# A change to a kernel

A Trainium2 kernel in raw Bass for eight cores. Each change is traced through the code before it is run; then its result is given, and at the end why.

## The inputs

The reference program's inputs, by name, type and shape, before any split over the cores:

~~~text
L0_attn_x: float32 [4, 2048, 2048]
L0_attn_wq: float32 [2048, 2048]
L0_attn_bq: float32 [2048]
L0_attn_wk: float32 [2048, 2048]
L0_attn_bk: float32 [2048]
L0_attn_wv: float32 [2048, 2048]
L0_attn_bv: float32 [2048]
L0_attn_gq: float32 [2048]
L0_attn_gk: float32 [2048]
L0_attn_w_mix: float32 [1, 5]
L0_attn_wo: float32 [2048, 2048]
L0_attn_bo: float32 [2048]
L0_ffn_w1: float32 [5632, 2048]
L0_ffn_w2: float32 [5632, 2048]
L0_ffn_w3: float32 [2048, 5632]
~~~

## The kernel

This version passes the check below. Parts that the changes do not touch are left out, as marked.

~~~python
import math
import numpy as np
import ml_dtypes
import concourse.bass as bass
import concourse.mybir as mybir
from concourse.bass_utils import run_bass_kernel_spmd
from contextlib import ExitStack
F32 = mybir.dt.float32
BF16 = mybir.dt.bfloat16
AX = mybir.AxisListType
ALU = mybir.AluOpType
ACT = mybir.ActivationFunctionType
L = 2048
DM = 2048
H = 16
HD = 128
HID = 5632
# ... lines 18 to 20 left out
EPS_LN = 1e-5
EPS_FFN = 1e-8
# ... lines 23 to 52 left out
NS = len(SEQ_SHIFTS)
DUP = 48
# ... lines 55 to 60 stand in the diff
    for si, s in enumerate(SEQ_SHIFTS):
        for t in range(8):
            use.setdefault(((t - s) // 8, (t - s) % 8), []).append((si, t))
    out = []
    for o in sorted({o for o, _ in use}):
# ... lines 66 to 72 stand in the diff
            out.append((o, tps[base], [use[(o, tp)] for tp in tps[base:base + m]]))
            base += m
    return out
GROUPS = key_groups()
NG = len(GROUPS)
# ... lines 78 to 82 left out
STRIPS = ([(k, st, tuple(range(16)), half) for k, st, half in
# ... lines 84 to 88 left out
NSTRIP = len(STRIPS)
NEWW = [S == 0 or STRIPS[S][:2] != STRIPS[S - 1][:2] for S in range(NSTRIP)]
LASTW = [S == NSTRIP - 1 or NEWW[S + 1] for S in range(NSTRIP)]
CB = []
_c = 0
for _S in range(NSTRIP):
    if NEWW[_S]:
        _b = _c
        _c += len(STRIPS[_S][2])
    CB.append(_b)
NCH = _c
SWAPS = [S for S in range(1, 20) if STRIPS[S][3] != STRIPS[S - 1][3]]
NU = 8 * NSTRIP
# ... lines 102 to 107 left out
DV_N, AC_N, SQ_N = {}, {}, {}
# ... lines 109 to 116 left out
NKQ = len(SQ_N)
# ... lines 118 to 132 left out
    for tb in range(1, 8):
        for q in range(4):
            per.setdefault(tb - 1, []).append(("X", 0, tb, q))
    for tb in range(8):
# ... lines 137 to 149 left out
    for at in sorted(per):
# ... lines 151 to 153 left out
FEED = feed_table()
NF = len(FEED)
# ... lines 156 to 163 left out
PAIRS = [(gi, bi, si, t) for gi, g in enumerate(GROUPS) for bi, prs in enumerate(g[2]) for (si, t) in prs]
NP = len(PAIRS)
# ... lines 166 to 170 left out
    for _i in range(NP):
        if _st >= 1 and not by_dve(_i):
            PROD[(_st, _i)] = len(PROD)
GP = [0]
for _g in GROUPS:
    GP.append(GP[-1] + sum(len(x) for x in _g[2]))
RUNS = []
GR = [0]
# ... lines 179 to 181 left out
        for _i in range(0, len(_bt), 2):
# ... lines 183 to 187 left out
NR = len(RUNS)
assert sum(r[4] for r in RUNS) == NP
# ... lines 190 to 260 left out
PLAN, AV_END = make_plan()
NSLOT = len(PLAN)
SLOT_OF = {s["u"]: v for v, s in enumerate(PLAN) if s["u"] is not None}
SM_SLOT = {}
for _v, _s in enumerate(PLAN):
    for _i in range(*_s["bg"]):
        if BG[_i][0] == "sma":
            SM_SLOT[BG[_i][1]] = _v
TR_N = {}
for _s in PLAN:
# ... lines 271 to 283 stand in the diff
assert _g == GT
S_GAM = max(max(GAM), SM_SLOT[3]) + 1
# ... lines 286 to 301 stand in the diff
                   ap=[[a.ap[0][0], np_]] + [list(d) for d in dims])
def dap(t_ap, off, dims):
    return bass.AP(tensor=t_ap.tensor, offset=off, ap=[list(d) for d in dims])
def build_nc(debug=False):
    nc = bass.Bass("TRN2", target_bir_lowering=False)
    ins = {}
# ... lines 308 to 314 left out
    ]:
        ins[nm] = nc.dram_tensor(nm, shp, F32, kind="ExternalInput").ap()
    y_out = nc.dram_tensor("y", [8, 128, 2048], F32, kind="ExternalOutput").ap()
    k_h = nc.dram_tensor("k_h", [4, 8, NW, 512], F32).ap()
    v_h = nc.dram_tensor("v_h", [4, 8, NW, 512], F32).ap()
    rk_h = nc.dram_tensor("rk_h", [NW, 8], F32).ap()
# ... lines 321 to 326 stand in the diff
    def sb(name, cols, dt=F32, at=None):
        nb = cols * (2 if dt == BF16 else 4)
        if at is None:
            at = o[0]
            o[0] += (nb + 31) // 32 * 32
            assert o[0] <= top, name
        return nc.alloc_sbuf_tensor_at(name, [128, cols], dt, offset=at)
    ident = sb("ident", 128)
    ones = sb("ones", 128)
    wm = sb("wm", 8)
    o_gacc = o[0]
    gacc = sb("gacc", GT)
    gcol = sb("gcol", 4)
    th = sb("th", 8)
    ssq = sb("ssq", 96)
    rr = sb("rr", 24)
    rt = sb("rt", 24)
# ... lines 344 to 346 left out
    lnst = sb("lnst", 8 * 24, at=o_gacc)
    lnmv = sb("lnmv", 16, at=o_gacc + 8 * 24 * 4)
    lnrs = sb("lnrs", 16, at=o_gacc + 8 * 24 * 4 + 64)
# ... lines 350 to 360 stand in the diff
    o_stg = o[0]
# ... lines 362 to 377 stand in the diff
    bank += [pair[:, 0:512], pair[:, 512:1024]]
    def sem(name):
        return es.enter_context(nc.semaphore(name))
# ... lines 381 to 383 left out
    dv_lo = sem("dv_lo")
    pe_u = sem("pe_u")
    pe_w = sem("pe_w")
    dv_ev = sem("dv_ev")
    ac_ev = sem("ac_ev")
    ac_sq = sem("ac_sq")
    dv_q = sem("dv_q")
    k_st = [[sem("k_st%d%d" % (st, b)) for b in range(2)] for st in range(4)]
# ... lines 392 to 398 stand in the diff
    gam_ld = [sem("gam_ld%d" % i) for i in range(GB)]
    x_sp = [sem("x_sp%d" % i) for i in range(8)]
# ... lines 401 to 404 left out
    dv_g = sem("dv_g")
    pe_g = sem("pe_g")
# ... lines 407 to 415 left out
    dv_tr = sem("dv_tr")
    p_ld = [sem("p_ld%d" % i) for i in range(4)]
    x_ld = [sem("x_ld%d" % i) for i in range(2)]
    bo_ld = sem("bo_ld")
    dv_xr = sem("dv_xr")
    dv_bo = sem("dv_bo")
    dv_ln = sem("dv_ln")
    ac_ln = sem("ac_ln")
    dv_x2 = sem("dv_x2")
    fw_ld = [sem("fw_ld%d" % i) for i in range(4)]
# ... lines 426 to 435 stand in the diff
    dv_y = sem("dv_y")
    y_st = sem("y_st")
    def wait_unit(e, u):
        e.wait_ge(pe_w if PU[u][0] == "w" else pe_u, PU[u][1])
    def wait_evac(e, u):
        if u in SQ_N:
            e.wait_ge(ac_sq, SQ_N[u])
        elif u in DV_N:
            e.wait_ge(dv_ev, DV_N[u])
        else:
            e.wait_ge(ac_ev, AC_N[u])
# ... lines 447 to 449 left out
        kind, st, _, half, tb = unit(u)
# ... lines 451 to 457 left out
    def wait_ev(e, u):
# ... lines 459 to 463 left out
            e.wait_ge(s, val)
        if kind in ("K", "Q"):
# ... lines 466 to 471 stand in the diff
        return u % 6 if u < 96 or u >= NL0 else u % 4
    def bank_of(u):
# ... lines 474 to 476 left out
    def cst_ap(i, off=0, dims=None):
        dims = dims or [[1, 512]]
        return ap(cst, i * 512 + off, dims) if i < 4 else ap(sc, 1536 + off, dims)
    def xs_ap(tb, lo, j, n=1):
# ... lines 481 to 488 stand in the diff
    for k in range(NF):
        FEEDS[FEED[k][4]].append(k)
    def piece_dst(k, lo):
        f = FEED[k]
        if f[0] == "W":
# ... lines 494 to 505 stand in the diff
    Q_CNT = {st: 16 * (st + 1) for st in range(4)}
    BV_CNT = {0: 48, 1: 80, 2: 80, 3: 80}
# ... lines 508 to 511 left out
    def _(e):
# ... lines 513 to 517 left out
        def proj(u):
# ... lines 519 to 524 left out
            bk = bank_of(u)
# ... lines 526 to 547 left out
        def tr_ao(st, tb):
# ... lines 549 to 553 left out
            if st < 2:
                k = AO_N[(st, tb)]
                src, off = gam, (k % GB) * 512
                e.wait_ge(ao_ld[k % GB], 16 * (k // GB + 1))
            else:
                src, off = ab[st % 2], tb * 512
# ... lines 560 to 567 left out
        def tr_x2(tb):
            e.wait_ge(dv_x2, tb + 1)
            for ds in range(4):
                n = NTR0 + 4 * tb + ds
# ... lines 572 to 621 stand in the diff
            u = PLAN[v]["u"] if v < NSLOT else None
            if u is not None:
                proj(u)
# ... lines 625 to 648 stand in the diff
        def self_p(val):
            if val > vs["p"]:
                e.wait_ge(dv_p, val)
                vs["p"] = val
        def evac(u):
            kind, st, js, half, tb = unit(u)
            bk = bank_of(u)
# ... lines 656 to 663 left out
            elif kind == "Q":
# ... lines 665 to 680 left out
                for ci in range(1, 5):
                    e.drain(fusable=True)
                    e.scalar_tensor_tensor(qm, ap(pad, 8 - CH_SHIFTS[ci], [[136, 4], [1, 128]]),
                                           wm[:, ci:ci + 1], qm, ALU.mult, ALU.add)
                e.drain(fusable=True)
                e.tensor_tensor(qm, qm, ap(cst, 1536, [[128, 4], [1, 128]]), ALU.mult).then_inc(dv_q, 1)
            elif u >= NL0:
                i = u - NL0
# ... lines 689 to 695 stand in the diff
                e.tensor_tensor(acc_ap(ds, tb), acc_ap(ds, tb), eb, ALU.add).then_inc(dv_xr, 1)
                if tb == 0:
                    e.wait_ge(bo_ld, 16 * (ds + 1))
                e.drain(fusable=True)
                e.tensor_tensor(acc_ap(ds, tb), acc_ap(ds, tb), pad[:, 0:512], ALU.add).then_inc(dv_bo, 1)
        def low(k):
            e.wait_ge(ac_hi, k + 1)
            e.tensor_tensor(piece_dst(k, 1), ap(stg, (k % 4) * 512, [[1, 512]]), piece_dst(k, 0),
                            ALU.subtract).then_inc(dv_lo, 1)
        def tr_low(n, tb, j0):
            e.wait_ge(ac_tr, n + 1)
            e.tensor_tensor(xs_ap(tb, 1, j0, 4), bank[6 + n % 2], xs_ap(tb, 0, j0, 4),
# ... lines 708 to 714 stand in the diff
            if i == 0:
                e.wait_ge(dv_q, 8 * st + 8)
            if i == GR[gi]:
# ... lines 718 to 724 stand in the diff
        last_av = {}
        def attend(st, i):
            gi, bi, si, t = PAIRS[i]
# ... lines 728 to 740 left out
            if (st, i) in PROD:
                k = PROD[(st, i)]
                e.wait_ge(ac_pr, k + 1)
                dst = ap(ab[st % 2], t * 512, [[1, 512]])
                e.tensor_tensor(dst, dst, bank[4 + k % 2], ALU.add).then_inc(dv_p, 1)
                return
# ... lines 747 to 753 stand in the diff
        def rmix():
# ... lines 755 to 757 left out
            e.drain(fusable=True)
# ... lines 759 to 766 left out
        def soft_a(st):
# ... lines 768 to 773 left out
            e.drain(fusable=True)
            e.tensor_tensor(s2, s2, ap(mx, 0, [[1, 32], [0, 16]]), ALU.subtract).then_inc(dv_sm, 1)
        def soft_b(st):
            s2 = ap(sc, st * 512, [[16, 32], [1, 16]])
            e.wait_ge(ac_ex, st + 1)
            e.drain(fusable=True)
            e.tensor_reduce(mx[:, 0:32], s2, AX.X, ALU.add)
            e.drain(fusable=True)
# ... lines 782 to 838 stand in the diff
        for v in range(NSLOT + 3):
            pu = PLAN[v - 1]["u"] if 1 <= v <= NSLOT else None
            u = PLAN[v]["u"] if v < NSLOT else None
# ... lines 842 to 855 stand in the diff
            tb = v - (NSLOT - 8) - 3
# ... lines 857 to 859 left out
            if u is not None:
                for k in FEEDS[u]:
# ... lines 862 to 868 stand in the diff
                e.wait_ge(ac_sq, NKQ)
                e.tensor_reduce(rt[:, 0:24], ap(ssq, 0, [[4, 24], [1, 4]]), AX.X, ALU.add)
                e.drain(fusable=True)
                e.tensor_scalar(rt[:, 0:24], rt[:, 0:24], 1.0 / DM, EPS_RMS, ALU.mult, ALU.add)
                e.drain(fusable=True)
# ... lines 874 to 880 stand in the diff
                    if kind == "sc":
# ... lines 882 to 884 left out
                    elif kind == "rmix":
                        e.wait_ge(dv_s, 4 * NR)
                        rmix()
                    elif kind == "sma":
# ... lines 889 to 918 stand in the diff
            kind, st, js, half, tb = unit(u)
            bk = bank_of(u)
            eb = ap(ev, (u % 2) * 512, [[1, 512]])
            if kind in ("K", "Q"):
                e.wait_ge(dv_ev, DV_N[u])
# ... lines 924 to 931 left out
            elif u < NL0:
# ... lines 933 to 936 left out
                if kind == "V":
                    dst = dap(v_h, ((st * 8 + tb) * NW + DUP + half * 128) * 512, [[512, 128], [1, 512]])
# ... lines 939 to 942 left out
                else:
                    dst = dap(p_h, (st * 8 + tb) * 65536, [[512, 128], [1, 512]])
                    e.dma_start(out=dst, in_=eb).then_inc(p_st[tb % 2], 16)
        def high(k):
# ... lines 947 to 955 left out
            e.activation(piece_dst(k, 0), ap(stg, (k % 4) * 512, [[1, 512]]), ACT.Copy).then_inc(ac_hi, 1)
        def tr_high(n, tb, j0):
# ... lines 958 to 960 left out
            e.activation(xs_ap(tb, 0, j0, 4), bank[6 + n % 2], ACT.Copy).then_inc(ac_tr, 1)
        def product(st, i):
# ... lines 963 to 976 stand in the diff
            e.wait_ge(ready, tb + 1)
            e.activation(rs_t[:, 2 * tb + 1:2 * tb + 2], rs_t[:, 2 * tb:2 * tb + 1], ACT.Sqrt).then_inc(done, 1)
        for k in FEEDS[-1]:
            high(k)
        for v in range(NSLOT + 3):
# ... lines 982 to 1015 left out
            for g in GAM.get(v, []):
# ... lines 1017 to 1036 stand in the diff
    def _(e):
        for kvi in range(8):
            st = kvi % 4
            src = k_h if kvi < 4 else v_h
            for b in range(2):
                e.wait_ge((k_st if kvi < 4 else v_st)[st][b], 192)
# ... lines 1043 to 1056 stand in the diff
            f = FEED[k]
            if k >= 4:
                e.wait_ge(dv_lo, k - 3)
            if f[0] == "W":
                kind, st, js, _ = STRIPS[f[1]]
                w = ins[{"K": "wk", "Q": "wq", "V": "wv"}.get(kind, "wo")]
                src = dap(w, (st * 16 + js[f[2]]) * 65536, [[512, 128], [1, 512]])
            else:
                src = dap(ins["xT"], (f[1] * 8 + f[2]) * 262144 + f[3] * 512, [[2048, 128], [1, 512]])
# ... lines 1066 to 1091 left out
        def xres(i):
            u = NL0 + i
            ds, tb = unit(u)[1], unit(u)[4]
            if i >= 2:
                e.wait_ge(dv_xr, i - 1)
            e.dma_start(out=ap(ev, (u % 2) * 512, [[1, 512]]),
                        in_=dap(ins["xn"], tb * 262144 + ds * 512, [[2048, 128], [1, 512]])).then_inc(x_ld[u % 2], 16)
        def bo_in(ds):
            if ds >= 1:
# ... lines 1101 to 1112 stand in the diff
        e.dma_start(out=ones[:], in_=ins["cones"]).then_inc(c_ld, 16)
        e.dma_start(out=wm[:, 0:5], in_=dap(ins["wmix"], 0, [[0, 128], [1, 5]])).then_inc(c_ld, 16)
        for t_, nm in ((1, "bq"), (2, "gq"), (3, "gk")):
            tile_in(t_, nm, 0)
        tile_in(0, "bk", 0)
        tile_in(4, "bk", 1)
# ... lines 1119 to 1123 left out
        for v in range(NSLOT):
# ... lines 1125 to 1148 left out
                    tile_in(0, "bk", 2)
# ... lines 1150 to 1155 left out
                    tile_in(4, "bk", 3)
# ... lines 1157 to 1171 left out
            if u == NL0:
                for b in range(2):
                    e.wait_ge(p_st[b], 16 * (NL0 - NQ0) // 2)
# ... lines 1175 to 1182 stand in the diff
            for k in (FEEDS[u] if u >= NL0 else ()):
                if k + 4 < NF:
                    piece(k + 4)
            if u == S_SSQ + 1:
                e.wait_ge(dv_q, 32)
                e.wait_ge(dv_ev, NKQ)
# ... lines 1189 to 1191 left out
                for i, of in enumerate(OFFS):
                    e.dma_start(out=ap(rkg, i * 8, [[1, 8]]),
                                in_=dap(rk_h, row_of(of) * 8, [[8, 128], [1, 8]])).then_inc(rk_ld, 16)
            if u >= NL0:
                i = u - NL0
                if i == 12:
                    e.wait_ge(dv_g, 2)
                    for f in range(4):
                        fw_in(f)
                if i + 2 < 32:
# ... lines 1202 to 1213 stand in the diff
def st_next(u):
    return STRIPS[u // 8 + 1][1] if u // 8 + 1 < NSTRIP else None
# ... lines 1216 to 1268 left out
~~~

## The check

Each version is built for the chip and then run in the instruction-level simulator with its race detector on. The run must end, and the outputs must be finite and agree with the reference within bounds. A version can fail by a data race, a semaphore race, a deadlock, NaN or inf, wrong values, a read of memory that it has not written, or a refusal by the build. The simulator fills memory that was never written with NaN and refuses most reads of bytes that still belong to an earlier tile.

## Change 1, to the kernel above

~~~diff
--- before.py
+++ after.py
@@ -55,6 +55,7 @@
 NW = DUP + 256
 NST = 4
 RW = 22
+KVN, KVB = 6, 2
 PARTS = [(0, 1), (2, 3)]
 def key_groups():
     use = {}
@@ -66,7 +67,7 @@
         tps = sorted(tp for oo, tp in use if oo == o)
         n = len(tps)
         assert tps == list(range(tps[0], tps[0] + n))
-        k = -(-n // 4)
+        k = -(-n // KVB)
         base = 0
         for i in range(k):
             m = (n - base + (k - i) - 1) // (k - i)
@@ -271,13 +272,13 @@
     for _k in _s["tr"]:
         TR_N[_k] = len(TR_N)
 NTR0 = len(TR_N)
-GT = 528
+GT = 176
 GB = 4
 GAM = {}
 _g = 0
-for _v in range(2, NSLOT - 34):
+for _v in range(8, NSLOT - 34):
     _busy = PLAN[_v]["u"] is not None and sum(1 for f in FEED if f[4] == PLAN[_v]["u"]) >= 8
-    for _i in range(0 if _busy else 4):
+    for _i in range(0 if _busy else 2):
         if _g < GT:
             GAM.setdefault(_v, []).append(_g)
             _g += 1
@@ -286,16 +287,25 @@
 TR_BEFORE = sum(len(_s["tr"]) for _s in PLAN[:S_GAM])
 AO = [k for _s in PLAN for k in _s["tr"] if k[0] < 2]
 AO_N = {k: i for i, k in enumerate(AO)}
-FW = [(w, 0, h) for w in (0, 1) for h in (0, 1)]
-for _c in range(44):
-    if _c + 1 < 44:
-        FW += [(w, _c + 1, h) for w in (0, 1) for h in (0, 1)]
-    if _c >= 1:
-        FW += [(2, _c - 1, h) for h in (0, 1)]
-FW += [(2, 43, h) for h in (0, 1)]
+NC = 44
+FIRST = [(0, 0), (1, 0), (0, 1), (1, 1)] + [(g, hf) for g in range(2, 2 * NC) for hf in range(2)]
+N1 = {k: i for i, k in enumerate(FIRST)}
+PASSES = [(hf, ds) for hf in range(2) for ds in range(4)]
+NB = len(PASSES) * (NC // 2)
+FW = ([(w, c, h) for w in (0, 1) for c in range(NC) for h in range(2)]
+      + [(2, m, i) for i in range(len(PASSES)) for m in range(NC // 2)])
+FW_N = {f: i for i, f in enumerate(FW)}
+NF1 = 4 * NC
 PROD_AT = {k: p for p, k in PROD.items()}
-FW_N = {f: i for i, f in enumerate(FW)}
-GC = 4
+G2T = 176
+G2_W2, G2_W3 = (0, 38), (38, 84)
+G2 = {}
+for _w, (_a, _b) in enumerate((G2_W2, G2_W3)):
+    for _i in range(88):
+        G2.setdefault(_a + (_b - _a) * _i // 88, []).append(88 * _w + _i)
+G2_RED = {41: 1, 84: 2}
+G2_THR = {42: 1, 86: 2}
+HR = 48
 def ap(t, off, dims, p0=0, np_=128):
     a = t.ap()
     return bass.AP(tensor=a.tensor, offset=a.offset + p0 * a.ap[0][0] + off,
@@ -321,6 +331,9 @@
     xs_h = nc.dram_tensor("xs_h", [2, 8, 128, 4096], BF16).ap()
     ao_h = nc.dram_tensor("ao_h", [2, 128, 4096], F32).ap()
     p_h = nc.dram_tensor("p_h", [4, 8, 128, 512], F32).ap()
+    r_h = nc.dram_tensor("r_h", [8, 128, 2048], F32).ap()
+    sg_h = nc.dram_tensor("sg_h", [NC, 128, 1024], F32).ap()
+    hd_h = nc.dram_tensor("hd_h", [2, NC, 128, 1024], BF16).ap()
     base = (nc._sbuf_addr_for_side("left") + 63) // 64 * 64
     top = nc._sbuf_addr_for_side("right")
     o = [base]
@@ -350,11 +363,16 @@
     lnst2 = sb("lnst2", 8 * 24, at=o_gacc + 1024)
     lnmv2 = sb("lnmv2", 16, at=o_gacc + 1024 + 768)
     lnrs2 = sb("lnrs2", 16, at=o_gacc + 1024 + 768 + 64)
+    gacc2 = sb("gacc2", G2T)
+    o_xs = o[0]
     xs = sb("xs", 32768, BF16)
+    o_sc = o[0]
+    sc = sb("sc", 2048)
+    gam = sb("gam", 2048)
     o_acc = o[0]
     acc = sb("acc", 16384)
     ab = [sb("ab0", 4096, at=o_acc), sb("ab1", 4096, at=o_acc + 49152)]
-    kv = sb("kv", 6144, at=o_acc + 16384)
+    kv = sb("kv", KVN * KVB * 512, at=o_acc + 16384)
     cst = sb("cst", 2048, at=o_acc + 40960)
     o_w = o[0]
     ws = sb("ws", RW * 1024, BF16)
@@ -362,16 +380,19 @@
     stg = sb("stg", 2048)
     ev = sb("ev", 1024)
     pad = sb("pad", 544)
-    o_sc = o[0]
-    sc = sb("sc", 2048)
-    gam = sb("gam", 2048)
-    fw = sb("fw", 4096, at=o_sc)
-    q12 = [sb("q12_%d" % i, 2048, BF16, at=o_w + 2048 * s) for i, s in enumerate((10, 12, 16, 18))]
+    assert o_sc == o_xs + 65536 and o_stg == o_w + RW * 2048
+    fw0 = sb("fw0", 4096, at=o_sc)
+    fw = sb("fw", 4096, at=o_w + 2048 * 16)
+    q12 = [sb("q12_%d" % i, 2048, BF16, at=o_w + 2048 * s) for i, s in enumerate((10, 12, 0))]
+    q3 = [sb("q3_%d" % i, 1024, BF16, at=o_w + 2048 * s) for i, s in enumerate((8, 9, 0, 1))]
     qa = sb("qa", 1024, BF16, at=o_w + 2048 * 14)
-    sig = [sb("sig0", 512, at=o_w + 2048 * 15), pad]
-    sth = [sb("sth%d" % i, 2048, BF16, at=o_w + 4096 * i) for i in range(5)]
-    assert o_stg == o_w + RW * 2048
-    q3 = [sb("q3_%d" % i, 2048, BF16, at=o_w + 2048 * 20 + 4096 * i) for i in range(4)]
+    sg = [sb("sg%d" % i, 1024, at=o_w + 2048 * (2 + 2 * i)) for i in range(3)]
+    hst = [sb("hst%d" % i, 2048, BF16, at=o_stg + 4096 + 4096 * i) for i in range(2)]
+    gam2 = sb("gam2", 4096, at=o_acc + 49152)
+    hid = [sb("hid%d" % i, 1024, BF16, at=o_acc + 49152 + 2048 * i if i < 8 else o_xs + 2048 * (i - 8))
+           for i in range(HR)]
+    row = [sb("row%d" % i, 2048, at=at) for i, at in enumerate(
+        [o_acc + 8192 * i for i in range(6)] + [o_w + 2048 * 4, o_w + 2048 * 10])]
     es = ExitStack()
     bank = [es.enter_context(nc.psum_tensor("bank%d" % i, [128, 512], F32))[:] for i in range(6)]
     pair = es.enter_context(nc.psum_tensor("pair", [128, 1024], F32))
@@ -392,7 +413,7 @@
     v_st = [[sem("v_st%d%d" % (st, b)) for b in range(2)] for st in range(4)]
     p_st = [sem("p_st%d" % b) for b in range(2)]
     cst_ld = [sem("cst_ld%d" % i) for i in range(5)]
-    kv_ld = [sem("kv_ld%d" % i) for i in range(3)]
+    kv_ld = [sem("kv_ld%d" % i) for i in range(KVN)]
     dv_s = sem("dv_s")
     ac_pr = sem("ac_pr")
     dv_p = sem("dv_p")
@@ -426,10 +447,19 @@
     dv_fq = sem("dv_fq")
     pe_g1 = sem("pe_g1")
     ac_sg = sem("ac_sg")
+    sg_st = [sem("sg_st%d" % i) for i in range(3)]
+    sg_ld = [sem("sg_ld%d" % i) for i in range(3)]
     dv_mu = sem("dv_mu")
     ac_sh = sem("ac_sh")
     dv_sl = sem("dv_sl")
+    hd_st = [sem("hd_st%d" % i) for i in range(2)]
+    hd_ld = [sem("hd_ld%d" % i) for i in range(8)]
+    g2_ld = [sem("g2_ld%d" % i) for i in range(4)]
+    ac_g2 = sem("ac_g2")
+    rh_st = sem("rh_st")
+    rw_ld = [sem("rw_ld%d" % i) for i in range(8)]
     pe_g2 = sem("pe_g2")
+    pe_o = sem("pe_o")
     dv_ad = sem("dv_ad")
     dv_l2 = sem("dv_l2")
     ac_l2 = sem("ac_l2")
@@ -466,6 +496,11 @@
             e.wait_ge(ac_sq, SQ_N[u - 2])
         if kind == "Q":
             e.wait_ge(dv_q, q_count(u - 2))
+    def wait_g2(e, i, c):
+        if c < NC - 1:
+            e.wait_ge(pe_g2, (NC - 1) * i + c + 1)
+        else:
+            e.wait_ge(pe_o, 4 * i + 4)
     def q_count(u):
         return 8 * unit(u)[1] + unit(u)[4] + 1
     def bank_no(u):
@@ -481,8 +516,10 @@
         return ap(xs, tb * 4096 + lo * 2048 + j * 128, [[1, 128 * n]])
     def w_ap(ci, lo):
         return ap(ws, ((ci + 10 - NCH) % RW) * 1024 + lo * 512, [[1, 512]])
+    def acc_row(tb):
+        return (2 * (tb % 4) + tb // 4) * 2048
     def acc_ap(ds, tb):
-        return ap(acc, ds * 4096 + tb * 512, [[1, 512]])
+        return ap(acc, acc_row(tb) + ds * 512, [[1, 512]])
     def feeds_of(u):
         return [k for k in range(NF) if FEED[k][4] == u]
     FEEDS = {u: [] for u in range(-1, NU)}
@@ -494,12 +531,12 @@
             return w_ap(CB[f[1]] + f[2], lo)
         return xs_ap(f[2], lo, 4 * f[3], 4)
     KV_CNT = {}
-    kvn = [0, 0, 0]
+    kvn = [0] * KVN
     for kvi in range(8):
         for gi, g in enumerate(GROUPS):
             r = kvi * NG + gi
-            kvn[r % 3] += 16
-            KV_CNT[r] = kvn[r % 3]
+            kvn[r % KVN] += 16
+            KV_CNT[r] = kvn[r % KVN]
     K_CST = {S: (0 if STRIPS[S][1] % 2 == 0 else 4) for S in range(12) if STRIPS[S][0] == "K"}
     Q_S = [S_OF[("Q", st, 0)] for st in range(4)]
     K_CNT = {0: (0, 16), 1: (4, 16), 2: (0, 32), 3: (4, 32)}
@@ -572,50 +609,50 @@
                 e.wait_ge(dv_tr, n - 1)
                 for h in range(4):
                     m = e.transpose(bank[6 + n % 2][:, h * 128:(h + 1) * 128],
-                                    ap(acc, ds * 4096 + tb * 512 + h * 128, [[1, 128]]), ident[:])
+                                    ap(acc, acc_row(tb) + ds * 512 + h * 128, [[1, 128]]), ident[:])
                 m.then_inc(pe_tr, 1)
-        XB = (2, 3)
-        YB = (4, 5)
-        def first(c, q):
-            w, hf = q % 2, q // 2
-            bk = bank[(YB if w else XB)[hf]]
-            if c == 0:
-                if w == 0:
-                    e.wait_ge(dv_tr, NTR0 + 16 + 16 * hf)
-                wait_evac(e, NU - 6 + ((YB if w else XB)[hf] - (NU - 6) % 6) % 6)
-            elif w == 0:
-                e.wait_ge(ac_sg, 2 * (c - 1) + hf + 1)
+        XB = (2, 3, 4, 5)
+        def first(g, hf):
+            w, c, n = g // NC, g % NC, N1[(g, hf)]
+            b = XB[n % 4]
+            bk = bank[b]
+            if n < 4:
+                e.wait_ge(dv_tr, NTR0 + 16 + 16 * hf)
+                wait_evac(e, NU - 6 + (b - (NU - 6) % 6) % 6)
+            elif n - 4 < 2 * NC:
+                e.wait_ge(ac_sg, n - 3)
             else:
-                e.wait_ge(dv_mu, 2 * (c - 1) + hf + 1)
+                e.wait_ge(dv_mu, n - 3 - 2 * NC)
             for j in range(16):
                 if hf == 0 and j % 8 == 0:
                     e.wait_ge(dv_fq, FW_N[(w, c, j // 8)] + 1)
-                qw = ap(q12[(2 * c + w) % 4], j * 128, [[1, 128]])
+                qw = ap(q12[g % 3], j * 128, [[1, 128]])
                 e.matmul(bk, qw, ap(xs, hf * 16384 + j * 128, [[4096, 4], [1, 128]]),
                          start=(j == 0), stop=False)
                 m = e.matmul(bk, qw, ap(xs, hf * 16384 + 2048 + j * 128, [[4096, 4], [1, 128]]),
                              start=False, stop=(j == 15))
             m.then_inc(pe_g1, 1)
-        G2 = (0, 1, 6, 7)
-        def second(g):
-            e.wait_ge(dv_fq, FW_N[(2, GC * g + GC - 1, 1)] + 1)
-            for tb in range(8):
-                if tb % 4 == 0:
-                    e.wait_ge(dv_sl, 2 * (GC * g + GC - 1) + tb // 4 + 1)
-                for ds in range(4):
-                    n = g * 32 + tb * 4 + ds
-                    bk = bank[G2[n % 4]]
-                    if n >= 4:
-                        e.wait_ge(dv_ad, n - 3)
-                    elif n == 0:
-                        e.wait_ge(dv_ev, NKQ + 32)
-                        e.wait_ge(dv_tr, NTR0 + 32)
-                    for i in range(GC):
-                        c = GC * g + i
-                        e.matmul(bk, ap(sth[c % 5], tb * 128, [[1, 128]]),
-                                 ap(q3[c % 4], ds * 512, [[1, 512]]), start=(i == 0), stop=False)
-                        m = e.matmul(bk, ap(sth[c % 5], 1024 + tb * 128, [[1, 128]]),
-                                     ap(q3[c % 4], ds * 512, [[1, 512]]), start=False, stop=(i == GC - 1))
+        def second(i):
+            hf, ds = PASSES[i]
+            for c in range(NC):
+                if c % 2 == 0:
+                    e.wait_ge(dv_fq, FW_N[(2, c // 2, i)] + 1)
+                if ds == 0:
+                    n = NC * hf + c
+                    e.wait_ge(hd_ld[n % 8], 16 * (n // 8 + 1))
+                for t in range(4):
+                    if c == 0 and i >= 2:
+                        e.wait_ge(dv_ad, 4 * (i - 2) + t + 1)
+                    elif c == 0 and i == 1 and t == 0:
+                        e.wait_ge(dv_mu, 2 * NC)
+                    bk = bank[((0, 1, 6, 7), (2, 3, 4, 5))[i % 2][t]]
+                    hd = hid[(NC * hf + c) % HR]
+                    qw = ap(q3[(NC // 2 * i + c // 2) % 4], (c % 2) * 512, [[1, 512]])
+                    e.matmul(bk, ap(hd, t * 256, [[1, 128]]), qw, start=(c == 0), stop=False)
+                    m = e.matmul(bk, ap(hd, t * 256 + 128, [[1, 128]]), qw, start=False, stop=(c == NC - 1))
+                    if c == NC - 1:
+                        m.then_inc(pe_o, 1)
+                if c < NC - 1:
                     m.then_inc(pe_g2, 1)
         e.wait_ge(c_ld, 48)
         for v in range(NSLOT + 2):
@@ -625,24 +662,29 @@
             if v == NSLOT:
                 first(0, 0)
             if v == NSLOT + 1:
-                first(0, 1)
+                first(1, 0)
             if v == S_GAM:
                 e.wait_ge(dv_g, 1)
                 if TR_BEFORE:
                     e.wait_ge(dv_tr, TR_BEFORE)
-                e.matmul(bank[6][:, 0:3], ones[:], gcol[:, 0:3], start=True, stop=True).then_inc(pe_g, 1)
+                e.matmul(bank[6][:, 0:1], ones[:], gcol[:, 0:1], start=True, stop=True).then_inc(pe_g, 1)
             if v < NSLOT:
                 for st, tb in PLAN[v]["tr"]:
                     tr_ao(st, tb)
             tb = v - (NSLOT - 8) - 2
             if 0 <= tb < 8:
                 tr_x2(tb)
-        for c in range(44):
-            for q in range(2 if c == 0 else 0, 4):
-                first(c, q)
-            if c % GC == 0 and c > 0:
-                second(c // GC - 1)
-        second(44 // GC - 1)
+        first(0, 1)
+        first(1, 1)
+        for g in range(2, 2 * NC):
+            first(g, 0)
+            first(g, 1)
+            if g in G2_RED:
+                w = G2_RED[g]
+                e.wait_ge(dv_g, 2 * w + 1)
+                e.matmul(bank[6][:, 0:1], ones[:], gcol[:, w:w + 1], start=True, stop=True).then_inc(pe_g, 1)
+        for i in range(len(PASSES)):
+            second(i)
     @bl.vector
     def _(e):
         vs = {"p": 0}
@@ -689,7 +731,7 @@
                 ds = st
                 wait_unit(e, u)
                 if tb == 0:
-                    e.wait_ge(p_ld[ds], 16)
+                    e.wait_ge(p_ld[ds], 32)
                 e.tensor_tensor(acc_ap(ds, tb), bk, acc_ap(ds, tb), ALU.add).then_inc(dv_ev, 1)
                 e.wait_ge(x_ld[u % 2], 16 * (i // 2 + 1))
                 e.drain(fusable=True)
@@ -708,7 +750,7 @@
                             ALU.subtract).then_inc(dv_tr, 1)
         def kv_wait(kvi, gi):
             r = kvi * NG + gi
-            e.wait_ge(kv_ld[r % 3], KV_CNT[r])
+            e.wait_ge(kv_ld[r % KVN], KV_CNT[r])
         def score(st, i):
             gi, b0, si, t0, n = RUNS[i]
             r = st * NG + gi
@@ -718,7 +760,7 @@
                 kv_wait(st, gi)
             e.drain(fusable=True)
             e.tensor_tensor(pair[:, 0:512 * n], ap(ab[st % 2], t0 * 512, [[1, 512 * n]]),
-                            ap(kv, (r % 3) * 2048 + b0 * 512, [[1, 512 * n]]), ALU.mult)
+                            ap(kv, (r % KVN) * KVB * 512 + b0 * 512, [[1, 512 * n]]), ALU.mult)
             e.drain(fusable=True)
             e.tensor_reduce(ap(sc, st * 512 + t0 * 64 + si, [[64, n], [16, 4]]),
                             ap(pair, 0, [[512, n], [128, 4], [1, 128]]), AX.X, ALU.add).then_inc(dv_s, 1)
@@ -747,7 +789,7 @@
             for h in range(4):
                 dst = ap(ab[st % 2], t * 512 + h * 128, [[1, 128]])
                 m = e.scalar_tensor_tensor(
-                    dst, ap(kv, (r % 3) * 2048 + bi * 512 + h * 128, [[1, 128]]),
+                    dst, ap(kv, (r % KVN) * KVB * 512 + bi * 512 + h * 128, [[1, 128]]),
                     ap(sc, st * 512 + (t * 4 + h) * 16 + si, [[1, 1]]),
                     ap(cst, st * 512 + h * 128, [[1, 128]]) if fresh else dst, ALU.mult, ALU.add)
             m.then_inc(dv_p, 1)
@@ -782,57 +824,78 @@
             e.reciprocal(mx[:, 0:32], mx[:, 0:32])
             e.drain(fusable=True)
             e.tensor_tensor(s2, s2, ap(mx, 0, [[1, 32], [0, 16]]), ALU.mult).then_inc(dv_sb, 1)
-        def stats(tb, st_t, mv_t, rs_t, done):
+        def finish_stats(tb, st_t, mv_t, rs_t, done):
+            e.drain(fusable=True)
+            e.bn_aggr(mv_t[:, 2 * tb:2 * tb + 2], st_t[:, tb * 24:tb * 24 + 24])
+            e.drain(fusable=True)
+            e.tensor_scalar(rs_t[:, 2 * tb:2 * tb + 1], mv_t[:, 2 * tb + 1:2 * tb + 2], EPS_LN, None, ALU.add)
+            e.drain(fusable=True)
+            e.reciprocal(rs_t[:, 2 * tb:2 * tb + 1], rs_t[:, 2 * tb:2 * tb + 1]).then_inc(done, 1)
+        def stats(tb):
             e.drain(fusable=True)
             for ds in range(4):
-                e.bn_stats(st_t[:, tb * 24 + ds * 6: tb * 24 + ds * 6 + 6], acc_ap(ds, tb))
-            e.drain(fusable=True)
-            e.bn_aggr(mv_t[:, 2 * tb:2 * tb + 2], st_t[:, tb * 24:tb * 24 + 24])
-            e.drain(fusable=True)
-            e.tensor_scalar(rs_t[:, 2 * tb:2 * tb + 1], mv_t[:, 2 * tb + 1:2 * tb + 2], EPS_LN, None, ALU.add)
-            e.drain(fusable=True)
-            e.reciprocal(rs_t[:, 2 * tb:2 * tb + 1], rs_t[:, 2 * tb:2 * tb + 1]).then_inc(done, 1)
-        def norm(tb, mv_t, rs_t, ready, done):
+                e.bn_stats(lnst[:, tb * 24 + ds * 6: tb * 24 + ds * 6 + 6], acc_ap(ds, tb))
+            finish_stats(tb, lnst, lnmv, lnrs, dv_ln)
+        def norm(tb, rows, mv_t, rs_t, ready, done):
             e.wait_ge(ready, tb + 1)
-            a4 = ap(acc, tb * 512, [[4096, 4], [1, 512]])
-            e.drain(fusable=True)
-            e.tensor_scalar(a4, a4, mv_t[:, 2 * tb:2 * tb + 1], rs_t[:, 2 * tb + 1:2 * tb + 2],
+            e.drain(fusable=True)
+            e.tensor_scalar(rows, rows, mv_t[:, 2 * tb:2 * tb + 1], rs_t[:, 2 * tb + 1:2 * tb + 2],
                             ALU.subtract, ALU.mult).then_inc(done, 1)
+        def threshold(w):
+            e.wait_ge(pe_g, w + 1)
+            e.tensor_scalar(gcol[:, w:w + 1], bank[6][:, 0:1], 1.0 / (HID * DM), EPS_FFN, ALU.mult, ALU.add)
+            e.drain(fusable=True)
+            e.tensor_scalar(th[:, w:w + 1], gcol[:, w:w + 1], 0.5, None, ALU.mult)
+            e.tensor_scalar(th[:, 4 + w:5 + w], gcol[:, w:w + 1], -0.5, None, ALU.mult).then_inc(dv_g, 1)
         def quant(f):
-            w, c, h = FW[f]
-            dst = ap((q12[(2 * c + w) % 4] if w < 2 else q3[c % 4]), h * 1024, [[1, 1024]])
-            src = ap(fw, (f % 4) * 1024, [[1, 1024]])
+            w, a, b = FW[f]
             e.wait_ge(fw_ld[f % 4], 16 * (f // 4 + 1))
-            if w < 2 and c >= 2:
-                e.wait_ge(pe_g1, 4 * (c - 1))
-            if w == 2 and c >= 4:
-                e.wait_ge(pe_g2, 32 * (c // 4))
+            if w < 2:
+                g = NC * w + a
+                dst = ap(q12[g % 3], b * 1024, [[1, 1024]])
+                if g == 2 and b == 0:
+                    e.wait_ge(pe_w, CB[NSTRIP - 1])
+                elif g >= 3 and b == 0:
+                    e.wait_ge(pe_g1, N1[(g - 3, 1)] + 1)
+            else:
+                k = NC // 2 * b + a
+                dst = q3[k % 4][:]
+                if k == 2:
+                    e.wait_ge(pe_g1, N1[(2 * NC - 2, 1)] + 1)
+                elif k >= 4:
+                    wait_g2(e, (k - 4) // (NC // 2), 2 * ((k - 4) % (NC // 2)) + 1)
             if f == 0:
                 e.wait_ge(pe_w, CB[NSTRIP - 2])
-            if w == 0 and c == 1 and h == 0:
-                e.wait_ge(pe_w, NCH)
-            if w == 2 and c == 0 and h == 0:
-                e.wait_ge(dv_xr, 32)
+            src = ap(fw0 if f < 4 else fw, (f % 4) * 1024, [[1, 1024]])
             e.drain(fusable=True)
             e.tensor_scalar(qa[:], src, th[:, 4 + w:5 + w], None, ALU.is_lt)
             e.drain(fusable=True)
             e.scalar_tensor_tensor(dst, src, th[:, w:w + 1], qa[:], ALU.is_gt, ALU.subtract).then_inc(dv_fq, 1)
-        def gate(c, hf):
-            e.wait_ge(ac_sg, 2 * c + hf + 1)
-            e.wait_ge(pe_g1, 4 * c + 2 * hf + 2)
-            e.tensor_tensor(sig[hf][:, 0:512], sig[hf][:, 0:512], bank[(4, 5)[hf]], ALU.mult).then_inc(dv_mu, 1)
-        def hid_low(c, hf):
+        def gate(g, hf):
+            c = g - NC
+            if hf == 0:
+                e.wait_ge(sg_ld[c % 3], 16 * (c // 3 + 1))
+            n = N1[(g, hf)]
+            e.wait_ge(pe_g1, n + 1)
+            s_ = ap(sg[c % 3], hf * 512, [[1, 512]])
+            e.tensor_tensor(s_, s_, bank[(2, 3, 4, 5)[n % 4]], ALU.mult).then_inc(dv_mu, 1)
+        def hid_low(g, hf):
+            c = g - NC
             e.wait_ge(ac_sh, 2 * c + hf + 1)
-            e.tensor_tensor(ap(sth[c % 5], 1024 + hf * 512, [[1, 512]]), sig[hf][:, 0:512],
-                            ap(sth[c % 5], hf * 512, [[1, 512]]), ALU.subtract).then_inc(dv_sl, 1)
-        def add2(g, tb):
-            for ds in range(4):
-                n = g * 32 + tb * 4 + ds
-                e.wait_ge(pe_g2, n + 1)
-                if n >= 1:
-                    e.wait_ge(dv_ad, n)
-                e.tensor_tensor(acc_ap(ds, tb), bank[(0, 1, 6, 7)[n % 4]], acc_ap(ds, tb),
-                                ALU.add).then_inc(dv_ad, 1)
+            e.tensor_tensor(ap(hst[c % 2], hf * 1024 + 128, [[256, 4], [1, 128]]), ap(sg[c % 3], hf * 512, [[128, 4], [1, 128]]),
+                            ap(hst[c % 2], hf * 1024, [[256, 4], [1, 128]]), ALU.subtract).then_inc(dv_sl, 1)
+        def add_row(i, t):
+            hf, ds = PASSES[i]
+            tb = 4 * hf + t
+            e.wait_ge(pe_o, 4 * i + t + 1)
+            if ds == 0:
+                e.wait_ge(rw_ld[tb], 16)
+            r_ = ap(row[tb], ds * 512, [[1, 512]])
+            e.tensor_tensor(r_, r_, bank[((0, 1, 6, 7), (2, 3, 4, 5))[i % 2][t]], ALU.add).then_inc(dv_ad, 1)
+            e.drain(fusable=True)
+            e.bn_stats(lnst2[:, tb * 24 + ds * 6: tb * 24 + ds * 6 + 6], r_)
+            if ds == 3:
+                finish_stats(tb, lnst2, lnmv2, lnrs2, dv_l2)
         e.wait_ge(c_ld, 48)
         for k in FEEDS[-1]:
             low(k)
@@ -842,14 +905,10 @@
             if pu is not None:
                 evac(pu)
             if v == S_GAM + 1:
-                e.wait_ge(pe_g, 1)
-                e.tensor_scalar(gcol[:, 0:3], bank[6][:, 0:3], 1.0 / (HID * DM), EPS_FFN, ALU.mult, ALU.add)
-                e.drain(fusable=True)
-                e.tensor_scalar(th[:, 0:3], gcol[:, 0:3], 0.5, None, ALU.mult)
-                e.tensor_scalar(th[:, 4:7], gcol[:, 0:3], -0.5, None, ALU.mult).then_inc(dv_g, 1)
+                threshold(0)
             tb = v - (NSLOT - 8) - 2
             if 0 <= tb < 8:
-                norm(tb, lnmv, lnrs, ac_ln, dv_x2)
+                norm(tb, ap(acc, acc_row(tb), [[1, 2048]]), lnmv, lnrs, ac_ln, dv_x2)
             if 1 <= v <= NSLOT:
                 for st, tb in PLAN[v - 1]["tr"]:
                     tr_low(TR_N[(st, tb)], tb, 4 * st)
@@ -862,7 +921,7 @@
                     low(k)
             tb = v - (NSLOT - 8) - 1
             if 0 <= tb < 8:
-                stats(tb, lnst, lnmv, lnrs, dv_ln)
+                stats(tb)
             if u is not None and NSLOT - 16 + 2 <= v < NSLOT - 16 + 6:
                 quant(v - (NSLOT - 16 + 2))
             if v == S_SSQ:
@@ -874,7 +933,7 @@
                 e.reciprocal(rt[:, 0:24], rt[:, 0:24]).then_inc(dv_r, 1)
             if v == S_GAM:
                 e.wait_ge(ac_g, GT)
-                e.tensor_reduce(gcol[:, 0:3], ap(gacc, 0, [[176, 3], [1, 176]]), AX.X, ALU.add).then_inc(dv_g, 1)
+                e.tensor_reduce(gcol[:, 0:1], gacc[:, 0:GT], AX.X, ALU.add).then_inc(dv_g, 1)
             if v < NSLOT:
                 for b in range(*PLAN[v]["bg"]):
                     kind, st, i, _ = BG[b]
@@ -889,30 +948,31 @@
                         soft_a(st)
                     elif kind == "smb":
                         soft_b(st)
-        for c in range(44):
-            if c + 1 < 44:
-                for w in (0, 1):
-                    for h in (0, 1):
-                        quant(FW_N[(w, c + 1, h)])
-            gate(c, 0)
-            if c >= 1:
-                quant(FW_N[(2, c - 1, 0)])
-            hid_low(c, 0)
-            if c >= 1:
-                quant(FW_N[(2, c - 1, 1)])
-            gate(c, 1)
-            hid_low(c, 1)
-            if c % GC == 0 and c > 0:
-                for tb in range(8):
-                    add2(c // GC - 1, tb)
-        quant(FW_N[(2, 43, 0)])
-        quant(FW_N[(2, 43, 1)])
-        for tb in range(8):
-            add2(10, tb)
-            stats(tb, lnst2, lnmv2, lnrs2, dv_l2)
-            if tb >= 1:
-                norm(tb - 1, lnmv2, lnrs2, ac_l2, dv_y)
-        norm(7, lnmv2, lnrs2, ac_l2, dv_y)
+        for g in range(2 * NC):
+            if g in G2_RED:
+                w = G2_RED[g]
+                e.wait_ge(ac_g2, 88 * w)
+                e.tensor_reduce(gcol[:, w:w + 1], gacc2[:, 88 * w - 88:88 * w], AX.X, ALU.add).then_inc(dv_g, 1)
+            if g in G2_THR:
+                threshold(G2_THR[g])
+            quant(2 * g + 4)
+            quant(2 * g + 5)
+            if g >= NC:
+                for hf in range(2):
+                    gate(g, hf)
+                    hid_low(g, hf)
+        for k in range(4, NB):
+            quant(NF1 + k)
+            i, m = k // (NC // 2), k % (NC // 2)
+            if i >= 1 and 4 <= m < 8:
+                add_row(i - 1, m - 4)
+            if i == 4 and 5 <= m < 9:
+                norm(m - 5, row[m - 5][:], lnmv2, lnrs2, ac_l2, dv_y)
+        for t in range(4):
+            add_row(7, t)
+            if t >= 1:
+                norm(3 + t, row[3 + t][:], lnmv2, lnrs2, ac_l2, dv_y)
+        norm(7, row[7][:], lnmv2, lnrs2, ac_l2, dv_y)
     @bl.scalar
     def _(e):
         def unit_work(u):
@@ -963,14 +1023,14 @@
             gi, bi, si, t = PAIRS[i]
             k = PROD[(st, i)]
             r = (4 + st) * NG + gi
-            e.wait_ge(kv_ld[r % 3], KV_CNT[r])
+            e.wait_ge(kv_ld[r % KVN], KV_CNT[r])
             e.wait_ge(dv_sb, st + 1)
             if k >= 2:
                 kst, ki = PROD_AT[k - 2]
                 e.wait_ge(dv_p, kst * NP + ki + 1)
             for h in range(4):
                 m = e.activation(bank[4 + k % 2][:, h * 128:(h + 1) * 128],
-                                 ap(kv, (r % 3) * 2048 + bi * 512 + h * 128, [[1, 128]]), ACT.Copy,
+                                 ap(kv, (r % KVN) * KVB * 512 + bi * 512 + h * 128, [[1, 128]]), ACT.Copy,
                                  scale=ap(sc, st * 512 + (t * 4 + h) * 16 + si, [[1, 1]]))
             m.then_inc(ac_pr, 1)
         def root(tb, rs_t, ready, done):
@@ -1017,20 +1077,38 @@
                 e.wait_ge(gam_ld[g % GB], 16 * (g // GB + 1))
                 gt = ap(gam, (g % GB) * 512, [[1, 512]])
                 e.activation(gt, gt, ACT.Abs, accum_out=gacc[:, g:g + 1]).then_inc(ac_g, 1)
-        for c in range(44):
-            for hf in range(2):
-                e.wait_ge(pe_g1, 4 * c + 2 * hf + 1)
-                if c >= 1:
-                    e.wait_ge(dv_sl, 2 * (c - 1) + hf + 1)
-                elif hf == 0:
-                    e.wait_ge(pe_w, NCH)
-                    e.wait_ge(dv_bo, 32)
-                e.activation(sig[hf][:, 0:512], bank[(2, 3)[hf]], ACT.Sigmoid).then_inc(ac_sg, 1)
-                e.wait_ge(dv_mu, 2 * c + hf + 1)
-                if c >= 5:
-                    e.wait_ge(pe_g2, 32 * ((c - 5) // GC + 1))
-                e.activation(ap(sth[c % 5], hf * 512, [[1, 512]]), sig[hf][:, 0:512],
-                             ACT.Copy).then_inc(ac_sh, 1)
+        def sigmoid(g, hf):
+            n = N1[(g, hf)]
+            e.wait_ge(pe_g1, n + 1)
+            if n == 0:
+                e.wait_ge(pe_w, NCH)
+            if hf == 0 and g >= 3:
+                e.wait_ge(sg_st[g % 3], 16 * (g // 3))
+            e.activation(ap(sg[g % 3], hf * 512, [[1, 512]]), bank[(2, 3, 4, 5)[n % 4]],
+                         ACT.Sigmoid).then_inc(ac_sg, 1)
+            if hf == 1:
+                e.wait_ge(ac_sg, n + 1)
+                e.dma_start(out=dap(sg_h, g * 131072, [[1024, 128], [1, 1024]]),
+                            in_=sg[g % 3][:]).then_inc(sg_st[g % 3], 16)
+        for g in range(2 * NC):
+            if g == 0:
+                for k in range(4):
+                    sigmoid(*FIRST[k])
+            elif 2 <= g < NC:
+                sigmoid(g, 0)
+                sigmoid(g, 1)
+            elif g >= NC:
+                c = g - NC
+                for hf in range(2):
+                    e.wait_ge(dv_mu, 2 * c + hf + 1)
+                    if hf == 0 and c >= 2:
+                        e.wait_ge(hd_st[c % 2], 32 * (c // 2))
+                    e.activation(ap(hst[c % 2], hf * 1024, [[256, 4], [1, 128]]),
+                                 ap(sg[c % 3], hf * 512, [[128, 4], [1, 128]]), ACT.Copy).then_inc(ac_sh, 1)
+            for i in G2.get(g, []):
+                e.wait_ge(g2_ld[i % 4], 16 * (i // 4 + 1))
+                gt = ap(gam2, (i % 4) * 1024, [[1, 1024]])
+                e.activation(gt, gt, ACT.Abs, accum_out=gacc2[:, i:i + 1]).then_inc(ac_g2, 1)
         for tb in range(8):
             root(tb, lnrs2, dv_l2, ac_l2)
     @bl.gpsimd
@@ -1043,14 +1121,15 @@
             for gi, (of, tp0, blocks) in enumerate(GROUPS):
                 r = kvi * NG + gi
                 nb = len(blocks)
-                if r >= 3:
-                    if r - 3 < 4 * NG:
-                        e.wait_ge(dv_s, ((r - 3) // NG) * NR + GR[(r - 3) % NG + 1])
+                if r >= KVN:
+                    b = r - KVN
+                    if b < 4 * NG:
+                        e.wait_ge(dv_s, (b // NG) * NR + GR[b % NG + 1])
                     else:
-                        e.wait_ge(dv_p, ((r - 3) // NG - 4) * NP + GP[(r - 3) % NG + 1])
-                e.dma_start(out=ap(kv, (r % 3) * 2048, [[512, nb], [1, 512]]),
+                        e.wait_ge(dv_p, (b // NG - 4) * NP + GP[b % NG + 1])
+                e.dma_start(out=ap(kv, (r % KVN) * KVB * 512, [[512, nb], [1, 512]]),
                             in_=dap(src, ((st * 8 + tp0) * NW + row_of(of)) * 512,
-                                    [[512, 128], [NW * 512, nb], [1, 512]])).then_inc(kv_ld[r % 3], 16)
+                                    [[512, 128], [NW * 512, nb], [1, 512]])).then_inc(kv_ld[r % KVN], 16)
     @bl.sync
     def _(e):
         def piece(k):
@@ -1101,12 +1180,60 @@
                 e.wait_ge(dv_bo, 8 * ds)
             e.dma_start(out=pad[:, 0:512], in_=dap(ins["bo"], ds * 512, [[0, 128], [1, 512]])).then_inc(bo_ld, 16)
         def fw_in(f):
-            w, c, h = FW[f]
-            if f >= 4:
+            w, a, b = FW[f]
+            if f == 4:
+                e.wait_ge(pe_w, CB[NSTRIP - 1])
+                e.wait_ge(dv_lo, NF)
+            elif f >= 8:
                 e.wait_ge(dv_fq, f - 3)
-            e.dma_start(out=ap(fw, (f % 4) * 1024, [[1, 1024]]),
-                        in_=dap(ins[("w1", "w2", "w3")[w]], c * 262144 + h * 1024,
-                                [[2048, 128], [1, 1024]])).then_inc(fw_ld[f % 4], 16)
+            if w < 2:
+                src = dap(ins[("w1", "w2")[w]], a * 262144 + b * 1024, [[2048, 128], [1, 1024]])
+                dst = ap(fw0 if f < 4 else fw, (f % 4) * 1024, [[1, 1024]])
+            else:
+                src = dap(ins["w3"], 2 * a * 262144 + PASSES[b][1] * 512, [[2048, 128], [262144, 2], [1, 512]])
+                dst = ap(fw, (f % 4) * 1024, [[512, 2], [1, 512]])
+            e.dma_start(out=dst, in_=src).then_inc(fw_ld[f % 4], 16)
+        def r_out(tb):
+            e.wait_ge(dv_x2, tb + 1)
+            e.dma_start(out=dap(r_h, tb * 262144, [[2048, 128], [1, 2048]]),
+                        in_=ap(acc, acc_row(tb), [[1, 2048]])).then_inc(rh_st, 16)
+        def g2_in(i):
+            if i == 0:
+                e.wait_ge(rh_st, 128)
+                e.wait_ge(dv_tr, NTR0 + 32)
+            if i >= 4:
+                e.wait_ge(ac_g2, i - 3)
+            e.dma_start(out=ap(gam2, (i % 4) * 1024, [[1, 1024]]),
+                        in_=dap(ins[("w2", "w3")[i // 88]], (i % 88) // 2 * 262144 + (i % 2) * 1024,
+                                [[2048, 128], [1, 1024]])).then_inc(g2_ld[i % 4], 16)
+        def sg_in(c):
+            e.wait_ge(sg_st[c % 3], 16 * ((NC - 1 - c % 3) // 3 + 1))
+            if c >= 3:
+                e.wait_ge(dv_sl, 2 * (c - 3) + 2)
+            e.dma_start(out=sg[c % 3][:], in_=dap(sg_h, c * 131072, [[1024, 128], [1, 1024]])).then_inc(sg_ld[c % 3], 16)
+        def hd_out(c):
+            e.wait_ge(dv_sl, 2 * c + 2)
+            for hf in range(2):
+                e.dma_start(out=dap(hd_h, (hf * NC + c) * 131072, [[1024, 128], [1, 1024]]),
+                            in_=ap(hst[c % 2], hf * 1024, [[1, 1024]])).then_inc(hd_st[c % 2], 16)
+        def hd_in(n):
+            hf, c = n // NC, n % NC
+            if n < NC:
+                e.wait_ge(hd_st[c % 2], 32 * (c // 2 + 1))
+            if n == 0:
+                e.wait_ge(ac_g2, G2T)
+            elif n == 8:
+                e.wait_ge(pe_g1, len(FIRST))
+            elif n >= HR:
+                wait_g2(e, 3, n - HR)
+            if n >= 8:
+                e.wait_ge(hd_ld[n % 8], 16 * (n // 8))
+            e.dma_start(out=hid[n % HR][:], in_=dap(hd_h, n * 131072, [[1024, 128], [1, 1024]])).then_inc(hd_ld[n % 8], 16)
+        def row_in(tb):
+            e.dma_start(out=row[tb][:], in_=dap(r_h, tb * 262144, [[2048, 128], [1, 2048]])).then_inc(rw_ld[tb], 16)
+        def y_out_(tb):
+            e.wait_ge(dv_y, tb + 1)
+            e.dma_start(out=dap(y_out, tb * 262144, [[2048, 128], [1, 2048]]), in_=row[tb][:]).then_inc(y_st, 16)
         for k in range(4):
             piece(k)
         e.dma_start(out=ident[:], in_=ins["cid"]).then_inc(c_ld, 16)
@@ -1175,8 +1302,10 @@
                 e.wait_ge(dv_p, 4 * NP)
                 e.wait_ge(pe_tr, NTR0)
                 for ds in range(4):
-                    e.dma_start(out=ap(acc, ds * 4096, [[512, 8], [1, 512]]),
-                                in_=dap(p_h, ds * 524288, [[512, 128], [65536, 8], [1, 512]])).then_inc(p_ld[ds], 16)
+                    for hf in range(2):
+                        e.dma_start(out=ap(acc, hf * 2048 + ds * 512, [[4096, 4], [1, 512]]),
+                                    in_=dap(p_h, ds * 524288 + hf * 262144,
+                                            [[512, 128], [65536, 4], [1, 512]])).then_inc(p_ld[ds], 16)
                 bo_in(0)
                 xres(0)
                 xres(1)
@@ -1202,12 +1331,50 @@
                     xres(i + 2)
                 if tb == 7 and st_next(u) is not None:
                     bo_in(st_next(u))
-        for f in range(4, len(FW)):
+        for f in range(4, 8):
             fw_in(f)
         for tb in range(8):
-            e.wait_ge(dv_y, tb + 1)
-            e.dma_start(out=dap(y_out, tb * 262144, [[2048, 128], [512, 4], [1, 512]]),
-                        in_=ap(acc, tb * 512, [[4096, 4], [1, 512]])).then_inc(y_st, 16)
+            r_out(tb)
+        for i in range(4):
+            g2_in(i)
+        for g in range(2 * NC):
+            for f in (2 * g + 8, 2 * g + 9):
+                fw_in(f)
+            for i in G2.get(g, []):
+                if i + 4 < G2T:
+                    g2_in(i + 4)
+            if g == NC - 1:
+                for c in range(2):
+                    sg_in(c)
+            if g >= NC:
+                c = g - NC
+                if c >= 1:
+                    hd_out(c - 1)
+                if c + 2 < NC:
+                    sg_in(c + 2)
+            if g >= 85:
+                for n in range(3 * (g - 85), min(3 * (g - 84), 8)):
+                    hd_in(n)
+        hd_out(NC - 1)
+        e.wait_ge(pe_g1, len(FIRST))
+        nh = 8
+        for k in range(NB):
+            if k + 8 < NB:
+                fw_in(NF1 + k + 8)
+            while nh < min(HR, 16 + 3 * k):
+                hd_in(nh)
+                nh += 1
+            if 12 <= k < 20:
+                row_in(k - 12)
+            if k >= 3 * (NC // 2) + 8:
+                while nh < min(2 * NC, HR + 2 * (k - 3 * (NC // 2) - 8) + 2):
+                    hd_in(nh)
+                    nh += 1
+            if 4 * (NC // 2) + 12 <= k < 4 * (NC // 2) + 16:
+                y_out_(k - 4 * (NC // 2) - 12)
+        assert nh == 2 * NC
+        for tb in range(4, 8):
+            y_out_(tb)
         e.wait_ge(y_st, 128)
     blk.__exit__(None, None, None)
     return nc
~~~

### Trace

1. Hunks in order.
 - KVN, KVB = 6, 2: kv ring of six slots of two blocks; `key_groups` splits by 2.
 - GT 528→176; GAM starts at slot 8, two per slot; reduction over one matrix only.
 - New FIRST/N1/PASSES/FW tables and G2 schedule (w2, w3 magnitudes taken later).
 - DRAM r_h, sg_h, hd_h.
 - SBUF: gacc2 new; sc, gam moved behind xs; fw0, fw, q12, q3, sg, hst, gam2, hid, row as overlays.
 - Semaphores: six kv_ld, sg_st/ld, hd_st/ld, g2_ld, ac_g2, rh_st, rw_ld, pe_o.
 - acc layout becomes row-major per tb (`acc_row`); p_ld counts 32.
 - PE: `first(g, hf)` on banks 2–5, `second(i)` on eight banks.
 - DVE: threshold, gate, hid_low, add_row. ACT: sigmoid with spill DMA, magnitudes. gpsimd ring depth. SP: new loads and stores.

2. kv ring. 6·2·512 fp32 = 24576 bytes, the old 6144 columns, ending at o_acc+40960 where cst starts. Load r waits for consumption of r−6 by `dv_s` or `dv_p`, and the counts come from GR and GP, which follow the new groups. Each group has at most two blocks, so `[512, nb]` stays in its slot. Closed.

3. Weight ring overlays. Slots are 2048 bytes, index (ci+10−NCH)%22. The strip lengths are left out; the passing code's wait for `CB[NSTRIP - 2]` before slots 10–14 fits eight chunks per final strip: last strip 2–9, the one before 16–21, 0, 1. fw takes slots 16–21 plus 4096 bytes of stg; `if f == 4:` waits `pe_w` for CB[NSTRIP-1] and `dv_lo` NF. q12[2] (slots 0, 1) waits the same `pe_w`. sg (slots 2–7) waits `pe_w` NCH. hst0 begins at o_stg+4096 exactly where fw ends; hst1 is ev. Row 6 takes slots 4–7 after `hd_out(NC - 1)` has waited dv_sl 88; row 7 takes 10–13 after all of `pe_g1`. Closed.

4. Can fw_in(4) mix its increments with fw_in(0) on fw_ld[0], since it no longer waits `dv_fq`? Earlier SP passes `xres(31)`, which waits dv_xr 30; DVE reaches that after quant 0–3, called at slots NSLOT−14 to NSLOT−11, each behind its own fw_ld wait. Ordered.

5. First products. N1 gives n = 2g+hf for g ≥ 2, and 0..3 for (0,0), (1,0), (0,1), (1,1), which is the PE order. n=4 waits ac_sg 1; n=91 waits ac_sg 88, the last sigmoid; n=92 waits dv_mu 1, the gate of n=88; n=175 waits dv_mu 84. quant of g=3 waits pe_g1 3, the end of (0,1). k=2 into slots 0, 1 waits for (86,1), the last q12[2] user. No cycle appears: SP at g issues f=2g+8, needing quant 2g+4, which DVE does before gate(g).

6. sg spill counts: buffers 0, 1, 2 receive 15, 15, 14 stores; `(NC - 1 - c % 3) // 3 + 1` gives 15, 15, 14. hst reuse at c=2 waits hd_st 32; hd_out(0) is issued at g=45, before SP needs ACT at 46. Closed.

7. Second products. pe_g2 rises 43 per pass, pe_o 4. `wait_g2` uses 43i+c+1 or 4i+4. hid slots: n=48 waits pass 3, c=0, the last reader. 40·2048 bytes from o_xs is 81920 = xs 65536 + sc 8192 + gam 8192; hid[0..7] equals gam2's 16384 bytes and waits ac_g2 176. nh reaches 88 at k=93. dv_ad waits 4(i−2)+t+1 match add_row's order. Bank 6 before pass 0: `dv_fq` 177 follows threshold(2). Closed.

8. Thresholds. w=1 is computed at g=42 before quant(88); w=2 at g=86 before quant(176). dv_g runs 1 to 6 as PE and DVE wait. w=0 is computed once, at S_GAM+1, into th column 0 and column 4, and must live until quant(87), at loop g=41.

9. Does the smaller GT move anything that sits over gacc? `gacc = sb("gacc", GT)` is now 176·4 = 704 bytes, a multiple of 32. Hence gcol is at o_gacc+704 (16 bytes, rounded to 32) and th, eight columns, at o_gacc+736 to 768. ssq follows at 768 to 1152, then rr and rt.
 The overlays did not move: `lnst = sb("lnst", 8 * 24, at=o_gacc)` covers 768 bytes. With GT=528 gacc had 2112 bytes and held lnst and lnst2 (ending at 1920). Now lnst runs over gcol and all of th.

10. Who writes there, and when? `e.bn_stats(lnst[:, tb * 24 + ds * 6: ...]` for tb=7 writes columns 168–191, bytes 672–767. th[0] is lnst column 184 (ds=2, fifth field); th[4] is column 188 (ds=3, third field). stats(7) runs where `tb = v - (NSLOT - 8) - 1` is 7, at v=NSLOT. threshold(0) ran at S_GAM+1, and GAM ends before NSLOT−34; the first four quants need dv_g 2 before their loads, and they run by NSLOT−11. So stats(7) comes after threshold(0).

11. Who reads afterwards? The final loop calls `quant(2 * g + 4)` from f=4, with `th[:, 4 + w:5 + w]` and `th[:, w:w + 1]`, w=0 through f=87. It reads bn statistics of the last row block in place of ±half the mean magnitude. No line rewrites th[0] or th[4]: later `threshold` calls have w=1 and 2. Chunks 2–43 of w1 are therefore quantised against foreign numbers, and the gate activations are wrong for almost the whole hidden width.

12. Could this be reported as a race instead? threshold, bn_stats and quant are all DVE instructions, and quant starts with `e.drain(fusable=True)`, so the order is fixed. The Trainium skill's Vector engine page warns that a same-engine read after write needs something between; here drains and many instructions lie between. The bytes were written, so there is no NaN fill. Statistics of finite rows are finite.

13. lnmv and lnrs (768–896) now lie in ssq, whose sums were reduced at S_SSQ; lnst2 (1024–1792) lies on ssq's tail, rr, rt and whatever lines 344 to 346 allocate, used only near the end. th[1] and th[2] are computed after stats(7), and lnst2 starts above th. No further live value is shown to be lost.

14. Weighing: the new rings, overlays and waits close. The fault certain on every schedule is the shrunken gacc: lnst's last row block overwrites the w1 thresholds before 84 of 88 w1 pieces are quantised. The forecast is a run that ends with finite outputs that miss the reference.

Verdict before the run: it gives wrong values (chance of passing: 4 in 100).

### Result

The version read memory that it had not written, or went out of bounds.

~~~text
RuntimeError: Attempt to read data for sbuf tensor th_48 (id: 11) accessed memory that's potentially conflicting with
  - lnst_55 (line 346, 
~~~

## Trying a fix

Steps 9 to 11 found this fault. The message's `th_48` is `th`, and `lnst_55` is `lnst`, which overlies it after `GT` fell to 176. The simulator refuses the stale read. Line 346 is `sb`'s return in the failing version; the text is cut there.

~~~diff
--- before.py
+++ after.py
@@ -349,5 +349,5 @@
     wm = sb("wm", 8)
     o_gacc = o[0]
-    gacc = sb("gacc", GT)
+    gacc = sb("gacc", 480)
     gcol = sb("gcol", 4)
     th = sb("th", 8)
@@ -364,5 +364,5 @@
     lnmv2 = sb("lnmv2", 16, at=o_gacc + 1024 + 768)
     lnrs2 = sb("lnrs2", 16, at=o_gacc + 1024 + 768 + 64)
-    gacc2 = sb("gacc2", G2T)
+    gacc2 = sb("gacc2", G2T, at=o_gacc + 1024)
     o_xs = o[0]
     xs = sb("xs", 32768, BF16)
~~~

The 1920 bytes hold every statistics overlay, so `th` and `ssq` stay clear. They replace 1408 bytes and stay below the original 2112, so space should suffice. `gacc2` spans 1024 to 1728 and meets only `lnst2`, first written after DVE has waited `ac_g2` 176 and reduced both halves. `lnmv` and `lnrs` stay apart. The remaining risk is a second fault in the long final phase, whose counts recount cleanly. Chance of passing: 83 in 100.

The patched version passed the check.

The run confirms that clearing `th` of the overlays cures the fault; the patched version was not run on a chip. `gacc` holds all six statistics overlays. The patch adds no wait and keeps the rings, passes and `GT` of 176. It gives up part of `gacc`'s smaller footprint, and 480 is a literal that does not follow the overlays. Moving `gacc2` was not tested alone, so the need for it is unproven. `gacc2` now also lies on columns 256 to 431 of `gacc`, which nothing uses, since `GT` is 176.

## Why change 1 failed

The check states the deciding rule: the simulator refuses most reads of bytes that still belong to an earlier tile. The message shows that refusal between two tensors laid on the same bytes. Reading `th` under its own name after `stats` has written there through `lnst` breaks it. Before the change, `gacc` was long enough to hold the statistics overlays, and `th` lay beyond them. That the refused read is `quant`'s first one after `stats(7)` is likely.

A chip would give wrong values, by the code: no later line rewrites `th[0]` or `th[4]`, so most w1 pieces would be quantised against statistics. Not run on a chip.

The trace in hindsight. Steps 9 to 11 found the cause with the right byte counts for `gacc`, `gcol`, `th` and `lnst`; only step 9's end of 1920 belongs to `lnrs2`, since `lnst2` ends at 1792. Step 12 rightly rules out a race and the NaN fill, but it stops there and leaves out the refusal of a read under another name. The printed check already decides for a refused read, ahead of any comparison of values; step 14's forecast of a run that ends with finite outputs, and the verdict of wrong values, are therefore false.

Step 13 clears the other overlays loosely: `lnmv` and `lnrs` fall on `ssq`, and `lnst2` on `ssq`'s last 128 bytes and what follows. Those are harmless only if what they cover is dead by then, which cannot be shown in full because lines 344 to 346 of the first listing are not printed. The patched version removes those overlaps too, by the longer `gacc`. It lays `gacc2` under `lnst2` instead, where the order can be shown: DVE reduces the second half of `gacc2` at g=84, before any `add_row` writes `lnst2`.

To carry over. When a change shrinks a buffer that hosts overlays placed by a fixed offset, recompute each overlay's end against the new size. If a live tensor is then read under its own name after an overlay wrote its bytes, expect this simulator to refuse the read before any values are compared.
